# A change to a kernel

A Trainium2 kernel in Tile for eight cores. Each change is traced through the code before it is run; then its result is given, and at the end why.

## The reference

~~~python
import numpy as np
import jax
import jax.numpy as jnp
def _softmax(x, axis=-1):
    return jax.nn.softmax(x, axis=axis)
def _gelu(x):
    return jax.nn.gelu(x, approximate=True)
def _silu(x):
    return jax.nn.silu(x)
def _sigmoid(x):
    return jax.nn.sigmoid(x)
def _layernorm(x, axis=-1, eps=1e-05):
    m = jnp.mean(x, axis=axis, keepdims=True)
    v = jnp.var(x, axis=axis, keepdims=True)
    return (x - m) / jnp.sqrt(v + eps)
def _scatter_add(tgt, idx, src, axis=0):
    return tgt.at[idx].add(src)
def _segment_sum(src, seg, n):
    return jax.ops.segment_sum(src, seg, n)
kernel_name = 'mk_macaron_d1_jaxref_r8_faab82'
def setup_float32(seed: int=0):
    np.random.seed(seed)
    _w = jnp.asarray
    def _L0_attn_setup():
        import jax, jax.numpy as jnp
        import numpy as np
        B, S, D = (2, 256, 256)
        H, HD = (16, 128)
        NEG_INF = -1e+30
        def _rope_tables(seq_len, head_dim):
            freqs = 1.0 / 10000.0 ** (np.arange(0, head_dim, 2, dtype=np.float32) / head_dim)
            pos = np.arange(seq_len, dtype=np.float32)
            ang = np.outer(pos, freqs)
            return (jnp.asarray(np.cos(ang)), jnp.asarray(np.sin(ang)))
        def _apply_rope(x, cos, sin):
            x1 = x[..., 0::2]
            x2 = x[..., 1::2]
            rx1 = x1 * cos - x2 * sin
            rx2 = x1 * sin + x2 * cos
            return jnp.stack([rx1, rx2], axis=-1).reshape(x.shape)
        key = jax.random.key(0)
        ks = jax.random.split(key, 5)
        scale = 1.0 / np.sqrt(D)
        return {'x': jax.random.normal(ks[0], (B, S, D), dtype=jnp.float32), 'Wq': jax.random.normal(ks[1], (D, H * HD), dtype=jnp.float32) * scale, 'Wk': jax.random.normal(ks[2], (D, H * HD), dtype=jnp.float32) * scale, 'Wv': jax.random.normal(ks[3], (D, H * HD), dtype=jnp.float32) * scale, 'Wo': jax.random.normal(ks[4], (H * HD, D), dtype=jnp.float32) * scale}
    _L0_attn_in = _L0_attn_setup()
    def _L0_ffn_setup():
        import jax, jax.numpy as jnp
        import numpy as np
        NUM_EXPERTS = 4
        key = jax.random.key(0)
        k1, k2, k3 = jax.random.split(key, 3)
        B, N, H = (8, 256, 256)
        E = NUM_EXPERTS
        I = H * 4 // E
        x = jax.random.normal(k1, (B, N, H), dtype=jnp.float32)
        gate_up_proj = jax.random.normal(k2, (E, H, 2 * I), dtype=jnp.float32) * 0.02
        down_proj = jax.random.normal(k3, (E, I, H), dtype=jnp.float32) * 0.02
        return {'x': x, 'gate_up_proj': gate_up_proj, 'down_proj': down_proj}
    _L0_ffn_in = _L0_ffn_setup()
    _d = {'L0_attn_x': _L0_attn_in['x'], 'L0_attn_Wq': _L0_attn_in['Wq'], 'L0_attn_Wk': _L0_attn_in['Wk'], 'L0_attn_Wv': _L0_attn_in['Wv'], 'L0_attn_Wo': _L0_attn_in['Wo'], 'L0_ffn_gate_up_proj': _L0_ffn_in['gate_up_proj'], 'L0_ffn_down_proj': _L0_ffn_in['down_proj']}
    _x0 = _d['L0_attn_x']
    _d['L0_attn_x'] = jax.random.normal(jax.random.fold_in(jax.random.key(0), 1), (4, 1024, 256), dtype=_x0.dtype)
    del _x0
    return _d
def reference_float32(L0_attn_x, L0_attn_Wq, L0_attn_Wk, L0_attn_Wv, L0_attn_Wo, L0_ffn_gate_up_proj, L0_ffn_down_proj):
    def _L0_attn_ref(x, Wq, Wk, Wv, Wo):
        import jax, jax.numpy as jnp
        import numpy as np
        B, S, D = (2, 256, 256)
        H, HD = (16, 128)
        NEG_INF = -1e+30
        def _rope_tables(seq_len, head_dim):
            freqs = 1.0 / 10000.0 ** (np.arange(0, head_dim, 2, dtype=np.float32) / head_dim)
            pos = np.arange(seq_len, dtype=np.float32)
            ang = np.outer(pos, freqs)
            return (jnp.asarray(np.cos(ang)), jnp.asarray(np.sin(ang)))
        def _apply_rope(x, cos, sin):
            x1 = x[..., 0::2]
            x2 = x[..., 1::2]
            rx1 = x1 * cos - x2 * sin
            rx2 = x1 * sin + x2 * cos
            return jnp.stack([rx1, rx2], axis=-1).reshape(x.shape)
        b, s, _ = x.shape
        cos, sin = _rope_tables(s, HD)
        def split_heads(t):
            return t.reshape(b, s, H, HD).transpose(0, 2, 1, 3)
        q = split_heads(x @ Wq)
        k = split_heads(x @ Wk)
        v = split_heads(x @ Wv)
        q = _apply_rope(q, cos, sin)
        k = _apply_rope(k, cos, sin)
        scale = 1.0 / np.sqrt(HD)
        scores = jnp.einsum('bhqd,bhkd->bhqk', q, k) * scale
        causal = jnp.triu(jnp.ones((s, s), dtype=bool), k=1)
        scores = jnp.where(causal[None, None], NEG_INF, scores)
        attn = jax.nn.softmax(scores, axis=-1)
        ctx = jnp.einsum('bhqk,bhkd->bhqd', attn, v)
        ctx = ctx.transpose(0, 2, 1, 3).reshape(b, s, H * HD)
        return ctx @ Wo
    def _L0_ffn_ref(x, gate_up_proj, down_proj):
        import jax, jax.numpy as jnp
        import numpy as np
        NUM_EXPERTS = 4
        B, N, H = x.shape
        E, _, two_I = gate_up_proj.shape
        I = two_I // 2
        G = N // E
        x4 = x.reshape(B, G, E, H)
        gu = jnp.einsum('bgeh,ehd->bged', x4, gate_up_proj)
        gate, up = (gu[..., :I], gu[..., I:])
        inter = jax.nn.silu(gate) * up
        out = jnp.einsum('bgei,eih->bgeh', inter, down_proj)
        return out.reshape(B, N, H)
    x = L0_attn_x
    x = x + 0.5 * _L0_ffn_ref(_layernorm(x, axis=-1), L0_ffn_gate_up_proj, L0_ffn_down_proj)
    x = x + _L0_attn_ref(_layernorm(x, axis=-1), L0_attn_Wq, L0_attn_Wk, L0_attn_Wv, L0_attn_Wo)
    x = x + 0.5 * _L0_ffn_ref(_layernorm(x, axis=-1), L0_ffn_gate_up_proj, L0_ffn_down_proj)
    return x
_drawn_inputs = setup_float32
def setup_float32(seed=0):
    import zlib
    import numpy as np
    out = dict(_drawn_inputs(seed))
    spreads = {}
    factors = {'L0_ffn_gate_up_proj': 3.498, 'L0_ffn_down_proj': 3.497}
    for name, (base, spread) in spreads.items():
        noise = np.random.default_rng([zlib.crc32(name.encode()), seed]).standard_normal(out[name].shape)
        drawn = base * np.exp(spread * noise) if base else spread * noise
        out[name] = jnp.asarray(drawn.astype(out[name].dtype))
    for name, factor in factors.items():
        out[name] = (out[name] * factor).astype(out[name].dtype)
    return out
def setup_inputs():
    return {k: jnp.asarray(v).astype(jnp.bfloat16) for k, v in setup_float32(0).items()}
def reference(**inputs):
    out = reference_float32(**{k: v.astype(jnp.float32) for k, v in inputs.items()})
    return jax.tree.map(lambda v: v.astype(jnp.bfloat16), out)
~~~

## The kernel

This version passes the check below.

~~~python
import numpy as np
import ml_dtypes
import concourse.bass as bass
from concourse import mybir
from concourse.replica_groups import get_cc_xor_peer_info
BF = mybir.dt.bfloat16
F32 = mybir.dt.float32
I32 = mybir.dt.int32
AF = mybir.ActivationFunctionType
OP = mybir.AluOpType
ET = mybir.EngineType
P = 128
S = 1024
D = 256
NH = 8
SCALE = 1.0 / np.sqrt(128.0)
EPS = 1e-5
def input_shard_spec():
    return {}
def _tables():
    freqs = 1.0 / 10000.0 ** (np.arange(0, P, 2, dtype=np.float32) / P)
    ang = np.outer(np.arange(S, dtype=np.float32), freqs)
    cos, sin = np.cos(ang).T, np.sin(ang).T
    c = np.repeat(cos, 2, axis=0)
    s = np.repeat(sin, 2, axis=0)
    s[0::2] *= -1.0
    return np.concatenate([c, s], axis=1).astype(ml_dtypes.bfloat16)
def kernel(tc, ins, outs):
    nc = tc.nc
    x, wq, wk, wv, wo = (ins["L0_attn_" + n] for n in ("x", "Wq", "Wk", "Wv", "Wo"))
    gup, dnp = ins["L0_ffn_gate_up_proj"], ins["L0_ffn_down_proj"]
    out = outs[0]
    tab_d = nc.inline_tensor(_tables(), name="rope_tab")
    id_d = nc.inline_tensor(np.eye(P).astype(ml_dtypes.bfloat16), name="ident_tab")
    with (
        tc.tile_pool(name="const", bufs=1) as cp,
        tc.tile_pool(name="work", bufs=2) as wp,
        tc.tile_pool(name="ptp", bufs=3) as ptp,
        tc.tile_pool(name="sps", bufs=2, space=bass.MemoryType.PSUM) as sp_,
        tc.tile_pool(name="mps", bufs=2, space=bass.MemoryType.PSUM) as mp_,
        tc.tile_pool(name="small", bufs=2, space=bass.MemoryType.PSUM) as smallp,
    ):
        def s_ps(shape, dtype=F32):
            return sp_.tile(shape, dtype, name="s", tag="s")
        def m_ps(shape, dtype=F32):
            return mp_.tile(shape, dtype, name="m", tag="m")
        def small(shape, dtype=F32):
            return smallp.tile(shape, dtype, name="small", tag="small")
        pid = nc.sync.partition_id()
        bidx = pid // 2
        par = pid % 2
        x_sb = cp.tile([P, 2, 2, D], BF, name="x_sb")
        xb = x[bass.ds(bidx, 1), :, :].rearrange("b (t p e) d -> t p (b e) d", t=2, p=P, e=4)
        for t in range(2):
            nc.sync.dma_start(out=x_sb[:, t], in_=xb[t, :, bass.ds(par * 2, 2), :])
        gu2 = cp.tile([P, 2, 2, 512], BF, name="gu2")
        nc.sync.dma_start(out=gu2[:], in_=gup[bass.ds(par * 2, 2), :, :].rearrange("e (k p) f -> p e k f", p=P))
        dn2 = cp.tile([P, 2, 2, D], BF, name="dn2")
        nc.sync.dma_start(out=dn2[:], in_=dnp[bass.ds(par * 2, 2), :, :].rearrange("e (k p) f -> p e k f", p=P))
        ident = cp.tile([P, P], BF, name="ident")
        nc.scalar.dma_start(out=ident[:], in_=id_d[:, :])
        wq_sb = cp.tile([P, 2, 1024], BF, name="wq_sb")
        wk_sb = cp.tile([P, 2, 1024], BF, name="wk_sb")
        wv_sb = cp.tile([P, 2, 1024], BF, name="wv_sb")
        for w_sb, w in ((wv_sb, wv), (wq_sb, wq), (wk_sb, wk)):
            nc.sync.dma_start(out=w_sb[:], in_=w[:, bass.ds(par * 1024, 1024)].rearrange("(k p) f -> p k f", p=P))
        tab = cp.tile([P, 2, S], BF, name="tab")
        nc.sync.dma_start(out=tab[:], in_=tab_d[:, :].rearrange("p (c s) -> p c s", c=2))
        wo_sb = cp.tile([P, NH, D], BF, name="wo_sb")
        nc.sync.dma_start(out=wo_sb[:], in_=wo[bass.ds(par * 1024, 1024), :].rearrange("(h p) f -> p h f", p=P))
        vpar = nc.vector.partition_id() % 2
        v_own = nc.vector.snap(vpar * 2)
        v_oth = nc.vector.snap(2 - vpar * 2)
        nhalf = cp.tile([P, 4], F32, name="nhalf")
        nc.gpsimd.memset(nhalf[:], -0.5)
        x1 = cp.tile([P, 2, 2, D], F32, name="x1")
        hx = cp.tile([P, 2, 512], BF, name="hx")
        hr = cp.tile([P, 2, 2, 512], BF, name="hr")
        h2T = cp.tile([P, 2, S], BF, name="h2T")
        qT = cp.tile([P, NH, S], BF, name="qT")
        kT = cp.tile([P, NH, S], BF, name="kT")
        v_sb = cp.tile([P, 8, NH, 130], BF, name="v_sb")
        nc.gpsimd.memset(v_sb[:, :, :, 128:129], 1.0)
        ctxT = cp.tile([P, NH, S], BF, name="ctxT")
        rl = cp.tile([P, NH, 8], F32, name="rl")
        rbuf = cp.tile([P, 2, 512], BF, name="rbuf")
        snd = cp.tile([P, 2, 512], BF, name="snd")
        ybuf = cp.tile([P, 2, 512], BF, name="ybuf")
        gbuf = cp.tile([P, 2, 8, 512], BF, name="gbuf")
        def layernorm(src, dst):
            st = wp.tile([P, 2, 6], F32, name="st", tag="st")
            mv = wp.tile([P, 2, 2], F32, name="mv", tag="mv")
            rs = wp.tile([P, 2], F32, name="rs", tag="rs")
            for e in range(2):
                nc.vector.bn_stats(out=st[:, e, :], in_=src[:, e, :])
                nc.vector.bn_aggr(out=mv[:, e, :], in_=st[:, e, :])
            nc.vector.tensor_scalar(out=rs[:], in0=mv[:, :, 1], scalar1=EPS, scalar2=None, op0=OP.add)
            nc.gpsimd.tensor_tensor(out=rs[:], in0=rs[:], in1=nhalf[:, :2], op=OP.pow)
            for e in range(2):
                nc.vector.tensor_scalar(out=dst[:, e, :], in0=src[:, e, :], scalar1=mv[:, e, 0:1], scalar2=rs[:, e:e + 1], op0=OP.subtract, op1=OP.mult)
        def transposed(h, out):
            ps = small([P, 2, 2, P], BF)
            for e in range(2):
                for k in range(2):
                    nc.tensor.transpose(out=ps[:, k, e, :], in_=h[:, e, k * P:(k + 1) * P], identity=ident[:])
            nc.vector.tensor_copy(out=out, in_=ps[:].rearrange("p k e q -> p (k e q)"))
        def ffn(src, dst, use_silu):
            h = wp.tile([P, 2, D], BF, name="h", tag="h")
            layernorm(src, h)
            hT = wp.tile([P, 2, 2, P], BF, name="hT", tag="hT")
            transposed(h, hT[:].rearrange("p k e q -> p (k e q)"))
            g_ps = m_ps([P, 2, 2, P])
            u_ps = m_ps([P, 2, 2, P])
            for ps, off in ((g_ps, 0), (u_ps, 256)):
                for e in range(2):
                    for c in range(2):
                        for k in range(2):
                            o = off + c * P
                            nc.tensor.matmul(ps[:, e, c, :], lhsT=gu2[:, e, k, o:o + P], rhs=hT[:, k, e, :], start=(k == 0), stop=(k == 1))
            it = wp.tile([P, 2, 2, P], BF, name="it", tag="it")
            th = wp.tile([P, 2, 2, P], F32, name="th", tag="th")
            if use_silu:
                nc.scalar.activation(th[:], g_ps[:], AF.Silu)
            else:
                nc.scalar.activation(th[:], g_ps[:], AF.Tanh, scale=0.5)
                nc.vector.scalar_tensor_tensor(out=th[:], in0=th[:], scalar=1.0, in1=g_ps[:], op0=OP.add, op1=OP.mult)
            nc.vector.tensor_tensor(out=it[:], in0=u_ps[:], in1=th[:], op=OP.mult)
            d_ps = m_ps([P, 2, D])
            for e in range(2):
                for c in range(2):
                    nc.tensor.matmul(d_ps[:, e, :], lhsT=it[:, e, c, :], rhs=dn2[:, e, c, :], start=(c == 0), stop=(c == 1))
            nc.vector.scalar_tensor_tensor(out=dst, in0=d_ps[:], scalar=0.5 if use_silu else 0.25, in1=src, op0=OP.mult, op1=OP.add)
        def popcount(v):
            return bin(v).count("1")
        def peer(arm, xor):
            return get_cc_xor_peer_info(arm.logical, xor, node_id_4=arm.node_id_4)
        def send(cc, sem, arm, xor, dst, src):
            pi = peer(arm, xor)
            cc.remote_dma(dst, src, remote_sem=cc.sems[sem], pid=pi.peer_pid, routing_id=pi.peer_routing_id, dma_engine_mask=pi.peer_dma_mask)
        def front(t, cc):
            ffn(x_sb[:, t], x1[:, t], True)
            h2 = wp.tile([P, 2, D], BF, name="h", tag="h")
            layernorm(x1[:, t], h2)
            transposed(h2, hx[:, t])
            for arm in tc.SwitchCoreId([ET.Pool], n=128):
                p = arm.logical % 2
                n = 0
                for xor in (1, 0):
                    send(cc, t, arm, xor, hr[:, t, p, :], hx[:, t])
                    n += popcount(peer(arm, xor).peer_dma_mask)
                cc.wait_inc(cc.sems[t], n, acquire=[hr[:, t]])
            for k in range(2):
                src = hr[:, t].rearrange("p r (k e q) -> p k q r e", k=2, e=2)[:, k]
                dst = h2T[:, k, t * 512:(t + 1) * 512].rearrange("p (q r e) -> p q r e", r=2, e=2)
                if k:
                    nc.vector.tensor_copy(out=dst, in_=src)
                else:
                    nc.scalar.copy(out=dst, in_=src)
        def proj_qk(h, t):
            qb = wp.tile([P, 2, 512], BF, name="qb", tag="qb", bufs=4)
            for i, w_sb in enumerate((wq_sb, wk_sb)):
                ps = m_ps([P, 512])
                for k in range(2):
                    nc.tensor.matmul(ps[:], lhsT=w_sb[:, k, h * P:(h + 1) * P], rhs=h2T[:, k, t * 512:(t + 1) * 512], start=(k == 0), stop=(k == 1))
                nc.scalar.copy(out=qb[:, i], in_=ps[:])
            qs = wp.tile([P, 2, 512], BF, name="qs", tag="qs", bufs=4)
            a = qb[:].rearrange("(i two) c f -> i two c f", two=2)
            s = qs[:].rearrange("(i two) c f -> i two c f", two=2)
            nc.sync.dma_start(out=s[:, 0], in_=a[:, 1])
            nc.sync.dma_start(out=s[:, 1], in_=a[:, 0])
            cos = tab[:, 0:1, t * 512:(t + 1) * 512].broadcast_to([P, 2, 512])
            sin = tab[:, 1:2, t * 512:(t + 1) * 512].broadcast_to([P, 2, 512])
            qc = wp.tile([P, 2, 512], BF, name="qc", tag="qc", bufs=3)
            nc.gpsimd.tensor_tensor(out=qc[:], in0=qb[:], in1=cos, op=OP.mult)
            nc.vector.tensor_tensor(out=qs[:], in0=qs[:], in1=sin, op=OP.mult)
            for i, dst in enumerate((qT, kT)):
                nc.vector.tensor_tensor(out=dst[:, h, t * 512:(t + 1) * 512], in0=qc[:, i], in1=qs[:, i], op=OP.add)
        def proj_v(i):
            for c in range(2):
                ps = m_ps([P, 512])
                for k in range(2):
                    nc.tensor.matmul(ps[:], lhsT=h2T[:, k, i * P:(i + 1) * P], rhs=wv_sb[:, k, c * 512:(c + 1) * 512], start=(k == 0), stop=(k == 1))
                nc.scalar.copy(out=v_sb[:, i, c * 4:c * 4 + 4, 0:128], in_=ps[:].rearrange("p (h d) -> p h d", d=P))
        def scores(h, t):
            npre = 4 * t
            pt = ptp.tile([P, npre * 512 + 1280 + 128], BF, name="pt", tag="pt")
            col = {}
            off = 0
            for j0 in range(0, npre + 4, 2):
                ps = s_ps([P, 1024])
                o = 0
                for j in (j0, j0 + 1):
                    trim = max(0, j - npre) * P
                    w = 512 - trim
                    nc.tensor.matmul(ps[:, o:o + w], lhsT=kT[:, h, j * P:(j + 1) * P], rhs=qT[:, h, t * 512 + trim:(t + 1) * 512], start=True, stop=True)
                    col[j] = off + o - trim
                    o += w
                nc.scalar.activation(pt[:, off:off + o], ps[:, 0:o], AF.Exp, scale=float(SCALE))
                if j0 >= npre:
                    step = 512 - (j0 - npre) * P
                    v = pt[:, off:off + 2 * step].rearrange("p (a b) -> p a b", b=step)[:, :, 0:P]
                    nc.gpsimd.affine_select(out=v, in_=v, pattern=[[0, 2], [1, P]], compare_op=OP.is_ge, fill=0.0, base=0, channel_multiplier=-1)
                off += o
            return pt, col
        def context(h, t, pt, col):
            npre = 4 * t
            cx = wp.tile([P, 4, P], BF, name="cx", tag="cx")
            for i2 in range(2):
                pv = small([P, 2, 130])
                for ii in range(2):
                    i = i2 * 2 + ii
                    last = npre + i
                    for j in range(last + 1):
                        c0 = col[j] + i * P
                        nc.tensor.matmul(pv[:, ii, 0:129], lhsT=pt[:, c0:c0 + P], rhs=v_sb[:, j, h, 0:129], start=(j == 0), stop=(j == last))
                r = rl[:, h, t * 4 + i2 * 2:t * 4 + i2 * 2 + 2]
                nc.vector.reciprocal(out=r, in_=pv[:, :, 128])
                nc.vector.tensor_tensor(out=cx[:, i2 * 2:i2 * 2 + 2, :], in0=pv[:, :, 0:128], in1=r.unsqueeze(2).broadcast_to([P, 2, P]), op=OP.mult)
            tp = small([P, 4, P], BF)
            for i in range(4):
                nc.tensor.transpose(out=tp[:, i, :], in_=cx[:, i, :], identity=ident[:])
            nc.vector.tensor_copy(out=ctxT[:, h, t * 512:(t + 1) * 512], in_=tp[:].rearrange("p a b -> p (a b)"))
        def wo_part(t, h0, h1):
            po = s_ps([P, 4, D])
            for e in range(4):
                for h in range(h0, h1):
                    nc.tensor.matmul(po[:, e, :], lhsT=ctxT[:, h, t * 512:(t + 1) * 512].rearrange("p (q e) -> p e q", e=4)[:, e, :], rhs=wo_sb[:, h, :], start=(h == h0), stop=(h == h1 - 1))
            return po
        acc = {}
        def wo_first(t, h1):
            po = wo_part(t, 0, h1)
            ot = wp.tile([P, 2, D], F32, name="ot", tag="ot", bufs=1)
            nc.vector.tensor_copy(out=ot[:], in_=po[:, bass.ds(v_oth, 2), :])
            ow = wp.tile([P, 2, D], F32, name="ow", tag="ow", bufs=1)
            nc.vector.tensor_tensor(out=ow[:], in0=po[:, bass.ds(v_own, 2), :], in1=x1[:, t], op=OP.add)
            acc[t] = (ot, ow)
        def post(t, h0, cc):
            po = wo_part(t, h0, NH)
            ot, ow = acc[t]
            nc.vector.tensor_tensor(out=snd[:, t].rearrange("p (e d) -> p e d", d=D), in0=po[:, bass.ds(v_oth, 2), :], in1=ot[:], op=OP.add)
            for arm in tc.SwitchCoreId([ET.Pool], n=128):
                send(cc, 2 + t, arm, 1, rbuf[:, t], snd[:, t])
                cc.wait_inc(cc.sems[2 + t], popcount(peer(arm, 1).peer_dma_mask), acquire=[rbuf[:, t]])
            nc.vector.tensor_tensor(out=ow[:], in0=po[:, bass.ds(v_own, 2), :], in1=ow[:], op=OP.add)
            x2 = wp.tile([P, 2, D], F32, name="x2", tag="x2", bufs=1)
            nc.vector.tensor_tensor(out=x2[:], in0=ow[:], in1=rbuf[:, t].rearrange("p (e d) -> p e d", d=D), op=OP.add)
            ffn(x2[:], ybuf[:, t].rearrange("p (e d) -> p e d", d=D), False)
            for arm in tc.SwitchCoreId([ET.Pool, ET.SP], n=128):
                me = arm.logical % 8
                send(cc, 4 + t, arm, me, gbuf[:, t, me, :], ybuf[:, t])
                if me == 0:
                    n = sum(popcount(get_cc_xor_peer_info(arm.logical ^ m, m, node_id_4=arm.node_id_4).peer_dma_mask) for m in range(8))
                    cc.wait_inc(cc.sems[4 + t], n, acquire=[gbuf[:, t]])
                    nc.sync.dma_start(
                        out=out[:, t * 512:(t + 1) * 512, :].rearrange("b (p e) d -> p b (e d)", e=4),
                        in_=gbuf[:, t].rearrange("p (b r) f -> p b (r f)", r=2),
                    )
        with tc.collective(replica_groups=[list(range(8))], shared_outs=[hr[:], rbuf[:], gbuf[:]], sems=6) as cc:
            front(0, cc)
            front(1, cc)
            units = [(h, t) for t in range(2) for h in range(NH)]
            LEAD = 3
            for u in units[:LEAD]:
                proj_qk(*u)
                if u[0] == 0:
                    for i in range(4):
                        proj_v(i)
            prev = None
            for n, u in enumerate(units):
                if n + LEAD < len(units):
                    proj_qk(*units[n + LEAD])
                if 4 <= n < 8:
                    proj_v(n)
                pt, col = scores(*u)
                if prev:
                    context(*prev)
                prev = (*u, pt, col)
                if n == 9:
                    wo_first(0, 6)
                    post(0, 6, cc)
                if n == 14:
                    wo_first(1, 5)
            context(*prev)
            post(1, 5, cc)
~~~

## The check

Each version is built for the chip and then run in the instruction-level simulator with its race detector on. The run must end, and the outputs must be finite and agree with the reference within bounds. A version can fail by a data race, a semaphore race, a deadlock, NaN or inf, wrong values, a read of memory that it has not written, or a refusal by the build. The simulator fills memory that was never written with NaN and refuses most reads of bytes that still belong to an earlier tile. Tile gives a tile its slot at its first write; tiles of one tag take their slots in the order in which the code first writes them, while other ready work may be reordered; a deadlock over slots is found when the kernel is built.

## Change 1, to the kernel above

~~~diff
--- before.py
+++ after.py
@@ -70,7 +70,6 @@
         nc.sync.dma_start(out=wo_sb[:], in_=wo[bass.ds(par * 1024, 1024), :].rearrange("(h p) f -> p h f", p=P))
         vpar = nc.vector.partition_id() % 2
         v_own = nc.vector.snap(vpar * 2)
-        v_oth = nc.vector.snap(2 - vpar * 2)
         nhalf = cp.tile([P, 4], F32, name="nhalf")
         nc.gpsimd.memset(nhalf[:], -0.5)
         x1 = cp.tile([P, 2, 2, D], F32, name="x1")
@@ -84,52 +83,23 @@
         ctxT = cp.tile([P, NH, S], BF, name="ctxT")
         rl = cp.tile([P, NH, 8], F32, name="rl")
         rbuf = cp.tile([P, 2, 512], BF, name="rbuf")
-        snd = cp.tile([P, 2, 512], BF, name="snd")
+        wsb = cp.tile([P, 2, 4, D], BF, name="wsb")
         ybuf = cp.tile([P, 2, 512], BF, name="ybuf")
         gbuf = cp.tile([P, 2, 8, 512], BF, name="gbuf")
-        def layernorm(src, dst):
-            st = wp.tile([P, 2, 6], F32, name="st", tag="st")
-            mv = wp.tile([P, 2, 2], F32, name="mv", tag="mv")
-            rs = wp.tile([P, 2], F32, name="rs", tag="rs")
-            for e in range(2):
+        def norm_stats(src, n):
+            st = wp.tile([P, n, 6], F32, name="st", tag="st", bufs=4)
+            mv = wp.tile([P, n, 2], F32, name="mv", tag="mv", bufs=4)
+            rs = wp.tile([P, n], F32, name="rs", tag="rs", bufs=4)
+            for e in range(n):
                 nc.vector.bn_stats(out=st[:, e, :], in_=src[:, e, :])
+            for e in range(n):
                 nc.vector.bn_aggr(out=mv[:, e, :], in_=st[:, e, :])
             nc.vector.tensor_scalar(out=rs[:], in0=mv[:, :, 1], scalar1=EPS, scalar2=None, op0=OP.add)
-            nc.gpsimd.tensor_tensor(out=rs[:], in0=rs[:], in1=nhalf[:, :2], op=OP.pow)
-            for e in range(2):
+            nc.gpsimd.tensor_tensor(out=rs[:], in0=rs[:], in1=nhalf[:, :n], op=OP.pow)
+            return mv, rs
+        def norm_apply(src, dst, mv, rs, n):
+            for e in range(n):
                 nc.vector.tensor_scalar(out=dst[:, e, :], in0=src[:, e, :], scalar1=mv[:, e, 0:1], scalar2=rs[:, e:e + 1], op0=OP.subtract, op1=OP.mult)
-        def transposed(h, out):
-            ps = small([P, 2, 2, P], BF)
-            for e in range(2):
-                for k in range(2):
-                    nc.tensor.transpose(out=ps[:, k, e, :], in_=h[:, e, k * P:(k + 1) * P], identity=ident[:])
-            nc.vector.tensor_copy(out=out, in_=ps[:].rearrange("p k e q -> p (k e q)"))
-        def ffn(src, dst, use_silu):
-            h = wp.tile([P, 2, D], BF, name="h", tag="h")
-            layernorm(src, h)
-            hT = wp.tile([P, 2, 2, P], BF, name="hT", tag="hT")
-            transposed(h, hT[:].rearrange("p k e q -> p (k e q)"))
-            g_ps = m_ps([P, 2, 2, P])
-            u_ps = m_ps([P, 2, 2, P])
-            for ps, off in ((g_ps, 0), (u_ps, 256)):
-                for e in range(2):
-                    for c in range(2):
-                        for k in range(2):
-                            o = off + c * P
-                            nc.tensor.matmul(ps[:, e, c, :], lhsT=gu2[:, e, k, o:o + P], rhs=hT[:, k, e, :], start=(k == 0), stop=(k == 1))
-            it = wp.tile([P, 2, 2, P], BF, name="it", tag="it")
-            th = wp.tile([P, 2, 2, P], F32, name="th", tag="th")
-            if use_silu:
-                nc.scalar.activation(th[:], g_ps[:], AF.Silu)
-            else:
-                nc.scalar.activation(th[:], g_ps[:], AF.Tanh, scale=0.5)
-                nc.vector.scalar_tensor_tensor(out=th[:], in0=th[:], scalar=1.0, in1=g_ps[:], op0=OP.add, op1=OP.mult)
-            nc.vector.tensor_tensor(out=it[:], in0=u_ps[:], in1=th[:], op=OP.mult)
-            d_ps = m_ps([P, 2, D])
-            for e in range(2):
-                for c in range(2):
-                    nc.tensor.matmul(d_ps[:, e, :], lhsT=it[:, e, c, :], rhs=dn2[:, e, c, :], start=(c == 0), stop=(c == 1))
-            nc.vector.scalar_tensor_tensor(out=dst, in0=d_ps[:], scalar=0.5 if use_silu else 0.25, in1=src, op0=OP.mult, op1=OP.add)
         def popcount(v):
             return bin(v).count("1")
         def peer(arm, xor):
@@ -137,114 +107,187 @@
         def send(cc, sem, arm, xor, dst, src):
             pi = peer(arm, xor)
             cc.remote_dma(dst, src, remote_sem=cc.sems[sem], pid=pi.peer_pid, routing_id=pi.peer_routing_id, dma_engine_mask=pi.peer_dma_mask)
-        def front(t, cc):
-            ffn(x_sb[:, t], x1[:, t], True)
-            h2 = wp.tile([P, 2, D], BF, name="h", tag="h")
-            layernorm(x1[:, t], h2)
-            transposed(h2, hx[:, t])
-            for arm in tc.SwitchCoreId([ET.Pool], n=128):
-                p = arm.logical % 2
-                n = 0
-                for xor in (1, 0):
-                    send(cc, t, arm, xor, hr[:, t, p, :], hx[:, t])
-                    n += popcount(peer(arm, xor).peer_dma_mask)
-                cc.wait_inc(cc.sems[t], n, acquire=[hr[:, t]])
+        def front_tile(t, e, cc):
+            src = x_sb[:, t, e:e + 1, :]
+            mv, rs = norm_stats(src, 1)
+            yield
+            h = wp.tile([P, 1, D], BF, name="h", tag="h", bufs=4)
+            norm_apply(src, h, mv, rs, 1)
+            yield
+            ps = small([P, 2, P], BF)
             for k in range(2):
-                src = hr[:, t].rearrange("p r (k e q) -> p k q r e", k=2, e=2)[:, k]
-                dst = h2T[:, k, t * 512:(t + 1) * 512].rearrange("p (q r e) -> p q r e", r=2, e=2)
-                if k:
-                    nc.vector.tensor_copy(out=dst, in_=src)
-                else:
-                    nc.scalar.copy(out=dst, in_=src)
-        def proj_qk(h, t):
-            qb = wp.tile([P, 2, 512], BF, name="qb", tag="qb", bufs=4)
-            for i, w_sb in enumerate((wq_sb, wk_sb)):
-                ps = m_ps([P, 512])
+                nc.tensor.transpose(out=ps[:, k, :], in_=h[:, 0, k * P:(k + 1) * P], identity=ident[:])
+            hT = wp.tile([P, 2, P], BF, name="hT", tag="hT", bufs=4)
+            nc.scalar.copy(out=hT[:], in_=ps[:])
+            yield
+            gu_ps = m_ps([P, 4, P])
+            for c in range(4):
                 for k in range(2):
-                    nc.tensor.matmul(ps[:], lhsT=w_sb[:, k, h * P:(h + 1) * P], rhs=h2T[:, k, t * 512:(t + 1) * 512], start=(k == 0), stop=(k == 1))
-                nc.scalar.copy(out=qb[:, i], in_=ps[:])
+                    nc.tensor.matmul(gu_ps[:, c, :], lhsT=gu2[:, e, k, c * P:(c + 1) * P], rhs=hT[:, k, :], start=(k == 0), stop=(k == 1))
+            th = wp.tile([P, 2, P], F32, name="th1", tag="th1", bufs=2)
+            nc.scalar.activation(th[:], gu_ps[:, 0:2, :], AF.Silu)
+            yield
+            it = wp.tile([P, 2, P], BF, name="it1", tag="it1", bufs=2)
+            nc.vector.tensor_tensor(out=it[:], in0=gu_ps[:, 2:4, :], in1=th[:], op=OP.mult)
+            d_ps = s_ps([P, D])
+            for c in range(2):
+                nc.tensor.matmul(d_ps[:], lhsT=it[:, c, :], rhs=dn2[:, e, c, :], start=(c == 0), stop=(c == 1))
+            yield
+            dst = x1[:, t, e:e + 1, :]
+            nc.vector.scalar_tensor_tensor(out=dst[:, 0, :], in0=d_ps[:], scalar=0.5, in1=src[:, 0, :], op0=OP.mult, op1=OP.add)
+            mv, rs = norm_stats(dst, 1)
+            yield
+            h2 = wp.tile([P, 1, D], BF, name="h", tag="h", bufs=4)
+            norm_apply(dst, h2, mv, rs, 1)
+            yield
+            ps = small([P, 2, P], BF)
+            for k in range(2):
+                nc.tensor.transpose(out=ps[:, k, :], in_=h2[:, 0, k * P:(k + 1) * P], identity=ident[:])
+            nc.scalar.copy(out=hx[:, t, e * 256:(e + 1) * 256], in_=ps[:].rearrange("p k q -> p (k q)"))
+            yield
+            if e == 1:
+                for arm in tc.SwitchCoreId([ET.Pool], n=128):
+                    p = arm.logical % 2
+                    n = 0
+                    for xor in (1, 0):
+                        send(cc, t, arm, xor, hr[:, t, p, :], hx[:, t])
+                        n += popcount(peer(arm, xor).peer_dma_mask)
+                    cc.wait_inc(cc.sems[t], n, acquire=[hr[:, t]])
+                yield
+                for k in range(2):
+                    s_ = hr[:, t].rearrange("p r (e k q) -> p k q r e", k=2, e=2)[:, k]
+                    d_ = h2T[:, k, t * 512:(t + 1) * 512].rearrange("p (q r e) -> p q r e", r=2, e=2)
+                    if k:
+                        nc.vector.tensor_copy(out=d_, in_=s_)
+                    else:
+                        nc.scalar.copy(out=d_, in_=s_)
+                yield
+        def proj_mm(h, t, i, qb):
+            w_sb = (wq_sb, wk_sb)[i]
+            ps = m_ps([P, 512])
+            for k in range(2):
+                nc.tensor.matmul(ps[:], lhsT=w_sb[:, k, h * P:(h + 1) * P], rhs=h2T[:, k, t * 512:(t + 1) * 512], start=(k == 0), stop=(k == 1))
+            nc.scalar.copy(out=qb[:, i], in_=ps[:])
+        def qb_tile():
+            return wp.tile([P, 2, 512], BF, name="qb", tag="qb", bufs=4)
+        def rope_a(qb, t):
             qs = wp.tile([P, 2, 512], BF, name="qs", tag="qs", bufs=4)
             a = qb[:].rearrange("(i two) c f -> i two c f", two=2)
             s = qs[:].rearrange("(i two) c f -> i two c f", two=2)
             nc.sync.dma_start(out=s[:, 0], in_=a[:, 1])
             nc.sync.dma_start(out=s[:, 1], in_=a[:, 0])
             cos = tab[:, 0:1, t * 512:(t + 1) * 512].broadcast_to([P, 2, 512])
-            sin = tab[:, 1:2, t * 512:(t + 1) * 512].broadcast_to([P, 2, 512])
             qc = wp.tile([P, 2, 512], BF, name="qc", tag="qc", bufs=3)
             nc.gpsimd.tensor_tensor(out=qc[:], in0=qb[:], in1=cos, op=OP.mult)
+            return qs, qc
+        def rope_b(h, t, qs, qc):
+            sin = tab[:, 1:2, t * 512:(t + 1) * 512].broadcast_to([P, 2, 512])
             nc.vector.tensor_tensor(out=qs[:], in0=qs[:], in1=sin, op=OP.mult)
             for i, dst in enumerate((qT, kT)):
                 nc.vector.tensor_tensor(out=dst[:, h, t * 512:(t + 1) * 512], in0=qc[:, i], in1=qs[:, i], op=OP.add)
-        def proj_v(i):
-            for c in range(2):
-                ps = m_ps([P, 512])
-                for k in range(2):
-                    nc.tensor.matmul(ps[:], lhsT=h2T[:, k, i * P:(i + 1) * P], rhs=wv_sb[:, k, c * 512:(c + 1) * 512], start=(k == 0), stop=(k == 1))
-                nc.scalar.copy(out=v_sb[:, i, c * 4:c * 4 + 4, 0:128], in_=ps[:].rearrange("p (h d) -> p h d", d=P))
-        def scores(h, t):
-            npre = 4 * t
-            pt = ptp.tile([P, npre * 512 + 1280 + 128], BF, name="pt", tag="pt")
-            col = {}
-            off = 0
-            for j0 in range(0, npre + 4, 2):
+        def proj_v(i, c):
+            ps = m_ps([P, 512])
+            for k in range(2):
+                nc.tensor.matmul(ps[:], lhsT=h2T[:, k, i * P:(i + 1) * P], rhs=wv_sb[:, k, c * 512:(c + 1) * 512], start=(k == 0), stop=(k == 1))
+            eng = nc.scalar.copy if c else nc.vector.tensor_copy
+            eng(out=v_sb[:, i, c * 4:c * 4 + 4, 0:128], in_=ps[:].rearrange("p (h d) -> p h d", d=P))
+        class Unit:
+            def __init__(self, h, t):
+                self.h, self.t, self.npre = h, t, 4 * t
+                self.groups = [(j, j + 1) for j in range(self.npre, self.npre + 4, 2)] + [(j, j + 1) for j in range(0, self.npre, 2)]
+                self.off, self.col, self.pv = 0, {}, None
+            def start(self):
+                self.pt = ptp.tile([P, self.npre * 512 + 1280 + 128], BF, name="pt", tag="pt")
+            def scores(self, g):
+                h, t, npre, pt = self.h, self.t, self.npre, self.pt
                 ps = s_ps([P, 1024])
-                o = 0
-                for j in (j0, j0 + 1):
+                o, off = 0, self.off
+                j0 = self.groups[g][0]
+                for j in self.groups[g]:
                     trim = max(0, j - npre) * P
                     w = 512 - trim
                     nc.tensor.matmul(ps[:, o:o + w], lhsT=kT[:, h, j * P:(j + 1) * P], rhs=qT[:, h, t * 512 + trim:(t + 1) * 512], start=True, stop=True)
-                    col[j] = off + o - trim
+                    self.col[j] = off + o - trim
                     o += w
                 nc.scalar.activation(pt[:, off:off + o], ps[:, 0:o], AF.Exp, scale=float(SCALE))
                 if j0 >= npre:
                     step = 512 - (j0 - npre) * P
                     v = pt[:, off:off + 2 * step].rearrange("p (a b) -> p a b", b=step)[:, :, 0:P]
                     nc.gpsimd.affine_select(out=v, in_=v, pattern=[[0, 2], [1, P]], compare_op=OP.is_ge, fill=0.0, base=0, channel_multiplier=-1)
-                off += o
-            return pt, col
-        def context(h, t, pt, col):
-            npre = 4 * t
-            cx = wp.tile([P, 4, P], BF, name="cx", tag="cx")
-            for i2 in range(2):
-                pv = small([P, 2, 130])
-                for ii in range(2):
-                    i = i2 * 2 + ii
-                    last = npre + i
-                    for j in range(last + 1):
-                        c0 = col[j] + i * P
-                        nc.tensor.matmul(pv[:, ii, 0:129], lhsT=pt[:, c0:c0 + P], rhs=v_sb[:, j, h, 0:129], start=(j == 0), stop=(j == last))
-                r = rl[:, h, t * 4 + i2 * 2:t * 4 + i2 * 2 + 2]
-                nc.vector.reciprocal(out=r, in_=pv[:, :, 128])
-                nc.vector.tensor_tensor(out=cx[:, i2 * 2:i2 * 2 + 2, :], in0=pv[:, :, 0:128], in1=r.unsqueeze(2).broadcast_to([P, 2, P]), op=OP.mult)
-            tp = small([P, 4, P], BF)
-            for i in range(4):
-                nc.tensor.transpose(out=tp[:, i, :], in_=cx[:, i, :], identity=ident[:])
-            nc.vector.tensor_copy(out=ctxT[:, h, t * 512:(t + 1) * 512], in_=tp[:].rearrange("p a b -> p (a b)"))
-        def wo_part(t, h0, h1):
-            po = s_ps([P, 4, D])
-            for e in range(4):
+                self.off += o
+            def context(self, i):
+                h, t, npre = self.h, self.t, self.npre
+                i2, ii = divmod(i, 2)
+                if i == 0:
+                    self.cx = wp.tile([P, 4, P], BF, name="cx", tag="cx", bufs=3)
+                if ii == 0:
+                    self.pv = small([P, 2, 130])
+                pv = self.pv
+                js = list(range(npre + i + 1))
+                for n, j in enumerate(js):
+                    c0 = self.col[j] + i * P
+                    nc.tensor.matmul(pv[:, ii, 0:129], lhsT=self.pt[:, c0:c0 + P], rhs=v_sb[:, j, h, 0:129], start=(n == 0), stop=(n == len(js) - 1))
+                if ii:
+                    r = rl[:, h, t * 4 + i2 * 2:t * 4 + i2 * 2 + 2]
+                    nc.vector.reciprocal(out=r, in_=pv[:, :, 128])
+                    nc.vector.tensor_tensor(out=self.cx[:, i2 * 2:i2 * 2 + 2, :], in0=pv[:, :, 0:128], in1=r.unsqueeze(2).broadcast_to([P, 2, P]), op=OP.mult)
+            def flip(self):
+                tp = small([P, 4, P], BF)
+                for i in range(4):
+                    nc.tensor.transpose(out=tp[:, i, :], in_=self.cx[:, i, :], identity=ident[:])
+                nc.vector.tensor_copy(out=ctxT[:, self.h, self.t * 512:(self.t + 1) * 512], in_=tp[:].rearrange("p a b -> p (a b)"))
+        part = {}
+        def wo_mm(t, g, h0, h1):
+            po = m_ps([P, 2, D])
+            for e in range(2):
                 for h in range(h0, h1):
-                    nc.tensor.matmul(po[:, e, :], lhsT=ctxT[:, h, t * 512:(t + 1) * 512].rearrange("p (q e) -> p e q", e=4)[:, e, :], rhs=wo_sb[:, h, :], start=(h == h0), stop=(h == h1 - 1))
-            return po
-        acc = {}
-        def wo_first(t, h1):
-            po = wo_part(t, 0, h1)
-            ot = wp.tile([P, 2, D], F32, name="ot", tag="ot", bufs=1)
-            nc.vector.tensor_copy(out=ot[:], in_=po[:, bass.ds(v_oth, 2), :])
+                    nc.tensor.matmul(po[:, e, :], lhsT=ctxT[:, h, t * 512:(t + 1) * 512].rearrange("p (q e) -> p e q", e=4)[:, g * 2 + e, :], rhs=wo_sb[:, h, :], start=(h == h0), stop=(h == h1 - 1))
+            if h1 < NH:
+                part[t, g] = wp.tile([P, 2, D], F32, name="wpart", tag="wpart", bufs=2)
+                nc.vector.tensor_copy(out=part[t, g][:], in_=po[:])
+            elif (t, g) in part:
+                nc.vector.tensor_tensor(out=wsb[:, t, g * 2:g * 2 + 2, :], in0=po[:], in1=part[t, g][:], op=OP.add)
+            else:
+                nc.vector.tensor_copy(out=wsb[:, t, g * 2:g * 2 + 2, :], in_=po[:])
+        def post(t, cc):
+            for arm in tc.SwitchCoreId([ET.Pool], n=128):
+                o = 2 - 2 * (arm.logical % 2)
+                send(cc, 2 + t, arm, 1, rbuf[:, t], wsb[:, t, o:o + 2, :].rearrange("p e d -> p (e d)"))
+                cc.wait_inc(cc.sems[2 + t], popcount(peer(arm, 1).peer_dma_mask), acquire=[rbuf[:, t]])
             ow = wp.tile([P, 2, D], F32, name="ow", tag="ow", bufs=1)
-            nc.vector.tensor_tensor(out=ow[:], in0=po[:, bass.ds(v_own, 2), :], in1=x1[:, t], op=OP.add)
-            acc[t] = (ot, ow)
-        def post(t, h0, cc):
-            po = wo_part(t, h0, NH)
-            ot, ow = acc[t]
-            nc.vector.tensor_tensor(out=snd[:, t].rearrange("p (e d) -> p e d", d=D), in0=po[:, bass.ds(v_oth, 2), :], in1=ot[:], op=OP.add)
-            for arm in tc.SwitchCoreId([ET.Pool], n=128):
-                send(cc, 2 + t, arm, 1, rbuf[:, t], snd[:, t])
-                cc.wait_inc(cc.sems[2 + t], popcount(peer(arm, 1).peer_dma_mask), acquire=[rbuf[:, t]])
-            nc.vector.tensor_tensor(out=ow[:], in0=po[:, bass.ds(v_own, 2), :], in1=ow[:], op=OP.add)
+            nc.vector.tensor_tensor(out=ow[:], in0=wsb[:, t, bass.ds(v_own, 2), :], in1=x1[:, t], op=OP.add)
+            yield
             x2 = wp.tile([P, 2, D], F32, name="x2", tag="x2", bufs=1)
             nc.vector.tensor_tensor(out=x2[:], in0=ow[:], in1=rbuf[:, t].rearrange("p (e d) -> p e d", d=D), op=OP.add)
-            ffn(x2[:], ybuf[:, t].rearrange("p (e d) -> p e d", d=D), False)
+            mv, rs = norm_stats(x2, 2)
+            yield
+            h3 = wp.tile([P, 2, D], BF, name="h3", tag="h3", bufs=1)
+            norm_apply(x2, h3, mv, rs, 2)
+            yield
+            ps = small([P, 2, 2, P], BF)
+            for e in range(2):
+                for k in range(2):
+                    nc.tensor.transpose(out=ps[:, e, k, :], in_=h3[:, e, k * P:(k + 1) * P], identity=ident[:])
+            hT = wp.tile([P, 2, 2, P], BF, name="hT3", tag="hT3", bufs=1)
+            nc.vector.tensor_copy(out=hT[:], in_=ps[:])
+            yield
+            it = wp.tile([P, 2, 2, P], BF, name="it", tag="it", bufs=1)
+            for e in range(2):
+                gu_ps = m_ps([P, 4, P])
+                for c in range(4):
+                    for k in range(2):
+                        nc.tensor.matmul(gu_ps[:, c, :], lhsT=gu2[:, e, k, c * P:(c + 1) * P], rhs=hT[:, e, k, :], start=(k == 0), stop=(k == 1))
+                th = wp.tile([P, 2, P], F32, name="th", tag="th", bufs=2)
+                nc.scalar.activation(th[:], gu_ps[:, 0:2, :], AF.Tanh, scale=0.5)
+                nc.vector.scalar_tensor_tensor(out=th[:], in0=th[:], scalar=1.0, in1=gu_ps[:, 0:2, :], op0=OP.add, op1=OP.mult)
+                nc.vector.tensor_tensor(out=it[:, e], in0=gu_ps[:, 2:4, :], in1=th[:], op=OP.mult)
+            yield
+            d_ps = m_ps([P, 2, D])
+            for e in range(2):
+                for c in range(2):
+                    nc.tensor.matmul(d_ps[:, e, :], lhsT=it[:, e, c, :], rhs=dn2[:, e, c, :], start=(c == 0), stop=(c == 1))
+            nc.vector.scalar_tensor_tensor(out=ybuf[:, t].rearrange("p (e d) -> p e d", d=D), in0=d_ps[:], scalar=0.25, in1=x2[:], op0=OP.mult, op1=OP.add)
+            yield
             for arm in tc.SwitchCoreId([ET.Pool, ET.SP], n=128):
                 me = arm.logical % 8
                 send(cc, 4 + t, arm, me, gbuf[:, t, me, :], ybuf[:, t])
@@ -255,30 +298,93 @@
                         out=out[:, t * 512:(t + 1) * 512, :].rearrange("b (p e) d -> p b (e d)", e=4),
                         in_=gbuf[:, t].rearrange("p (b r) f -> p b (r f)", r=2),
                     )
-        with tc.collective(replica_groups=[list(range(8))], shared_outs=[hr[:], rbuf[:], gbuf[:]], sems=6) as cc:
-            front(0, cc)
-            front(1, cc)
-            units = [(h, t) for t in range(2) for h in range(NH)]
+            yield
+        def drive(gens, lag):
+            gens = list(gens)
+            live = [(k * lag, g) for k, g in enumerate(gens)]
+            step = 0
+            while live:
+                nxt = []
+                for s0, g in live:
+                    if step >= s0:
+                        try:
+                            next(g)
+                        except StopIteration:
+                            continue
+                    nxt.append((s0, g))
+                live = nxt
+                step += 1
+        with (
+            tc.collective(replica_groups=[list(range(8))], shared_outs=[hr[:], rbuf[:], gbuf[:]], sems=6) as cc,
+            tc.manual_schedule(engines={ET.PE, ET.Activation, ET.DVE, ET.Pool}),
+        ):
+            drive([front_tile(t, e, cc) for t in range(2) for e in range(2)], 1)
+            units = [Unit(h, t) for t in range(2) for h in range(NH)]
             LEAD = 3
-            for u in units[:LEAD]:
-                proj_qk(*u)
-                if u[0] == 0:
+            pend = []
+            def start_proj(n):
+                if n < len(units):
+                    qb = qb_tile()
+                    return units[n], qb
+                return None
+            for n in range(LEAD):
+                u, qb = start_proj(n)
+                for i in range(2):
+                    proj_mm(u.h, u.t, i, qb)
+                pend.append((u, *rope_a(qb, u.t)))
+                if n == 0:
                     for i in range(4):
-                        proj_v(i)
-            prev = None
+                        for c in range(2):
+                            proj_v(i, c)
+                if n:
+                    p = pend.pop(0)
+                    rope_b(p[0].h, p[0].t, p[1], p[2])
+            vq = [(i, c) for i in range(4, 8) for c in range(2)]
+            posts = []
+            def tick():
+                if posts:
+                    try:
+                        next(posts[0])
+                    except StopIteration:
+                        posts.pop(0)
+            prev = pprev = None
             for n, u in enumerate(units):
-                if n + LEAD < len(units):
-                    proj_qk(*units[n + LEAD])
-                if 4 <= n < 8:
-                    proj_v(n)
-                pt, col = scores(*u)
-                if prev:
-                    context(*prev)
-                prev = (*u, pt, col)
+                pj = start_proj(n + LEAD)
+                u.start()
+                ng = len(u.groups)
+                for g in range(4):
+                    if g < ng:
+                        u.scores(g)
+                    if g == 0 and pprev:
+                        pprev.flip()
+                    if prev:
+                        prev.context(g)
+                    if g == 1 and pend:
+                        p = pend.pop(0)
+                        rope_b(p[0].h, p[0].t, p[1], p[2])
+                    if pj and g in (1, 3):
+                        proj_mm(pj[0].h, pj[0].t, g // 2, pj[1])
+                    if g in (0, 2) and n >= 2 and vq:
+                        proj_v(*vq.pop(0))
+                    if g == 2:
+                        tick()
+                if pj:
+                    pend.append((pj[0], *rope_a(pj[1], pj[0].t)))
+                pprev, prev = prev, u
                 if n == 9:
-                    wo_first(0, 6)
-                    post(0, 6, cc)
-                if n == 14:
-                    wo_first(1, 5)
-            context(*prev)
-            post(1, 5, cc)
+                    wo_mm(0, 0, 0, NH)
+                    wo_mm(0, 1, 0, NH)
+                    posts.append(post(0, cc))
+                if n == 15:
+                    wo_mm(1, 0, 0, 6)
+                    wo_mm(1, 1, 0, 6)
+            pprev.flip()
+            for g in range(4):
+                prev.context(g)
+            prev.flip()
+            for g in range(2):
+                wo_mm(1, g, 6, NH)
+            while posts:
+                tick()
+            for _ in post(1, cc):
+                pass
~~~

### Trace

1. The diff, hunk by hunk.
 - `v_oth` is removed. `snd` (2048 B) becomes `wsb` [P,2,4,D] BF (4096 B).
 - `layernorm` is split into `norm_stats` and `norm_apply`, with `st`/`mv`/`rs` at bufs=4.
 - `ffn`, `transposed` and `front` become the generator `front_tile`, one per (t, e). It uses tags `h`, `hT`, `th1`, `it1`, `small`, `m`, `s`, and `hx` is now ordered (e k q).
 - `proj_qk` becomes `proj_mm`, `rope_a` and `rope_b`. `proj_v` takes c and copies on ScalarE or VectorE.
 - `Unit` replaces `scores`/`context`; diagonal groups come first, and `flip` is separate with `cx` bufs=3.
 - `wo_mm` goes through `m` and `wpart`. `post` is a generator with one-slot tags.
 - The main loop interleaves all of this under `tc.manual_schedule` on PE, Activation, DVE and Pool.

2. `v_oth`, `snd`. Does any use remain? `post` reads only `v_own`. The other half is `o = 2 - 2 * (arm.logical % 2)`, a Python number inside the arm: 2 for even cores, 0 for odd. That equals the old `2 - vpar*2`, given logical parity equals partition parity, which `p = arm.logical % 2` for `hr` also needs. No name dangles.

3. `norm_stats` with n=1: `src = x_sb[:, t, e:e + 1, :]`, `mv[:, :, 1]` is [P,1], `rs` [P,1], `nhalf[:, :1]`. With n=2 the shapes are the old ones. GpSimd touches SBUF only. Shapes agree.

4. `front_tile` data. `gu_ps` chunks c=0,1 hold gate columns 0..255 and c=2,3 hold up columns 256..511, 2048 B, one bank. Each chunk's two matmuls finish before the next chunk's `start`, so a cleared bit costs no partial sum. `d_ps` contracts `it[:, c, :]` with `dn2[:, e, c, :]`, scale 0.5 after Silu, as in the reference. `hx[:, t, e*256:]` holds (k q), and the reader unpacks `"p r (e k q) -> p k q r e"`. Destination order (q r e) gives token 4q+2r+e, matching the load `par * 2`. Both sides of the layout changed together.

5. `drive` with lag 1: do slots run out under a fixed queue order? Generator k runs stage s-k at step s, lower k first. At step 4, g0 stage 4 reads its `gu_ps` for the last time, then g1 opens its own; at step 5 g1 closes and g2 opens. At most two `m` tiles live. `d_ps` opens at stage 4 and closes at stage 5, again two at most in `s`. `th1` has the same two. `small` opens and closes in one stage. `h`, `mv`, `hT` have four each and live one stage longer. Every release precedes in program order the first write that needs it.

6. Is `hx[:, t]` complete before its send? g0 writes e=0 at step 7, g1 writes e=1 at step 8, and the send is at step 9. For t=1 it is steps 9, 10, 11. The Pool wait on `cc.sems[t]` counts two sends, the old count. Pool's later work cannot hold back the peer's send, since both cores issue the same order.

7. Rope pipeline. After the prologue units 0 and 1 have `rope_b`, and `pend` holds u2. Loop n=0 at g=1 finishes u2 and later appends u3; n=1 finishes u3, so trip n finishes unit n+2. `scores` of unit n therefore has its `qT`/`kT`. Last: u15 projected at n=12, finished at n=13, scored at n=15. `qb` and `qs` (4) and `qc` (3) hold at most about two live.

8. `proj_v`. Token blocks 0..3 come in the prologue. `vq` has 8 entries, two per trip from n=2, empty after n=5. The first t=1 context runs at n=9. Copies never touch column 128, set by `memset(v_sb[:, :, :, 128:129], 1.0)`. VectorE reading PSUM is legal, as the Trainium skill's PSUM page gives it.

9. `Unit.scores` bytes. Diagonal group 0 gives offset 0, 512+384=896; group 1 gives 896, 256+128, ending at 1280. Mask blocks: 0 and 512 with step 512; 896 and 1152 with step 256. All lie on written columns; the slice bound 1408 equals the t=0 width. For t=1 prefix groups take 1280..2303 and 2304..3327, below 3456. `col[j] + i*P` for j=npre+3, i=3: 1280-128-384+384=1152, the right block. Matmuls at o=512 start a new bank.

10. Context. All of a unit's groups run in trip n, its contexts in trip n+1, and the flip at g=0 of n+2. `pt` needs two of three slots. `small` at g=2: could three be open? tp closed at g=0, pv A closed at g=1 by the multiply, pv B open, and the tick's `ps` opens and closes within the tick. Two live, which fits `bufs=2`. `cx` is at most two live out of three.

11. `wo_mm`. At the end of n=9, unit 7 was flipped at g=0 of n=9, so all t=0 heads of `ctxT` exist. At n=15, unit 13 has flipped, so heads 0..5 of t=1 exist. After the loop u14 flips, u15 gets context and flip, then heads 6..7 run. `part[1,0]` and `part[1,1]` fill both `wpart` slots; t=0 goes straight to `wsb`. Columns `g * 2 + e` cover all four token residues, so no `wsb` element is unwritten at the send.

12. `post(0)` ticks at n=10..15, six of its seven stages; the final send falls in `while posts: tick()`. `post(1)` starts only then. One-slot `x2`, `ow`, `h3`, `hT3` and `it` are therefore closed before reuse. `gu_ps` opens twice inside one tick, each read before the next tile is needed. `hT` is (e k q), read as `hT[:, e, k, :]`.

13. Collective hang? Pool order is equal on all cores: sems 0, 1, 2, 4, 3, 5. Core 0 waits on sem 4 before its sem 3 send, and the other cores' sem 4 sends need no later act of core 0. `rbuf`, `gbuf` and the semaphores are separate per t, so no wait can be filled by the wrong increment. SP's output DMAs wait only on what precedes them; all rope DMAs have been traced by n=12.

14. Space: constants about 130 KiB, `pt` about 20 KiB, work tags near 45 KiB, below about 208 KiB. PSUM: `s` 2×2 banks, `m` 2, `small` 2, exactly 8. How `tc.manual_schedule` treats a switch spanning SP is not printed, and the Trainium skill does not say.

15. Values: rounding the own partial to BF in `wsb` is small beside BF outputs; Tanh with 0.25 still equals half a SiLU.

16. Weighing: no fault was found. The riskiest access is the tick's `small` tile beside an open `pv` under fixed order, closed by the multiply under `if ii:` that releases pv A. The remaining doubt is builder behaviour for the manual order. The forecast is a pass.

Verdict before the run: it passes the check (chance of passing: 80 in 100).

### Result

The version passed the check.

## Why change 1 passed

A near version gave wrong values:

~~~text
AssertionError: relative error 7.232295e-01 > 2e-2
assert 0.7232294870059724 < 0.02
~~~

From that version to this one:

~~~diff
--- before.py
+++ after.py
@@ -385,4 +385,6 @@
             for g in range(2):
                 wo_mm(1, g, 6, NH)
+            while posts:
+                tick()
             for _ in post(1, cc):
                 pass
~~~

`post` yields seven times. `posts.append(post(0, cc))` runs at the end of trip n=9, and `if g == 2: tick()` then gives one step in each of trips 10 to 15, six in all. The sixth ends after `ybuf[:, t]` is written. The seventh holds `send(cc, 4 + t, ...)` and, on the arm with `me == 0`, the `nc.sync.dma_start` that writes `out[:, t * 512:(t + 1) * 512, :]`. For t=0 only `while posts: tick()` reaches it.

The near version lacks that loop. It goes on to `for _ in post(1, cc)`, a fresh generator, and drops post(0) suspended. No instruction is emitted that sends `ybuf[:, 0]` or stores rows 0 to 511 of each batch, and no count is announced on `cc.sems[4]`, so nothing hangs or races. The rule comes from the code: a generator emits only the stages it is driven through.

The message, relative error 7.232295e-01, fits half of the output missing: half the energy lost would give about 0.707. The exact error formula and the initial content of `out` are not printed; the 0.707 assumes a root-sum-square ratio and unwritten rows that read as zeros, and the finite error shows only that they were not NaN. A chip run is not run, but the store would be absent from that program too.

The trace in hindsight. The forecast was right. Step 12 decided it: "six of its seven stages; the final send falls in `while posts: tick()`" recounts exactly.

Step 6 is false in "The Pool wait on `cc.sems[t]`": `cc.wait_inc` by default executes nothing; the later readers of `hr[:, t]`, the two `h2T` copies, wait.

Step 13 is false in "Core 0 waits on sem 4 before its sem 3 send": Pool holds no wait there; the output DMA reading `gbuf[:, t]` waits.

The slot, column and space numbers of steps 5, 7 to 11 and 14 recount. The result settles step 14's doubt on `tc.manual_schedule` with a switch spanning SP for this build. Step 16's riskiest place, the `small` tile, holds, but the near run points to step 12's drain.

To carry over. When straight-line code becomes a generator stepped by a loop, count its yields against the steps that loop gives, and check that a drain runs the remaining stages, above all the one holding the send and the output store.
